# Gated cross-attention and a top-8 routed expert feed-forward over sixteen batches

A Trainium2 kernel in raw Bass, and a series of changes to it. Each change is traced through the code, then its result is given.

The first stage loops over 16 batches of 256 tokens: SP loads rows, PE forms transposes, scores, values and router logits in PSUM, ACT and DVE evacuate and normalise them, and Pool scatters index and coefficient pairs into per-expert slot lists in DRAM. The second stage loops over the 32 routed experts: Pool gathers token rows by slot, PE runs the up and down products on weights and activations split into fp16 pairs, ACT scales each result by its slot coefficient, and Pool adds it into `out`. Buffers such as `slots`, `qs` and `ks` have two halves chosen by `par`, and weight chunks pass through a ring of three. Order between engines comes only from counting semaphores such as `s_full` and `s_free`. `dve_order` and `pool_order` order dependent instructions on one engine, and `stage1` separates the two stages.

## The inputs

The reference program's inputs, by name, type and shape:

~~~text
x: float32 [16, 256, 1024]
ctx_512: float32 [16, 256, 256]
g_xattn: float32 [1]
g_ffn: float32 [1]
L0_ffn_w_cls: float32 [64, 1024]
L0_ffn_bias: float32 [64]
L0_ffn_w_gate_up: float32 [32, 1024, 1024]
L0_ffn_w_down: float32 [32, 512, 1024]
~~~

## The kernel

This version passes the check below. Parts that the changes do not touch are left out, as marked.

~~~python
from contextlib import ExitStack
import concourse.bass as bass
from concourse import mybir
F32 = mybir.dt.float32
F16 = mybir.dt.float16
I32 = mybir.dt.int32
U32 = mybir.dt.uint32
ALU = mybir.AluOpType
ACT = mybir.ActivationFunctionType
AXX = mybir.AxisListType.X
P = 128
D = 32
G = 4
KV = 8
NH = G * KV
S = 256
T2 = S // P
H = NH * D
KB = H // P
NROUTED = 32
NALL = 64
TOPK = 8
CAP = 512
CT = CAP // P
FF = 512
FB = FF // P
ROUTE_SCALE = 1.5
LN_EPS = 1e-5
ROUTE_EPS = 1e-20
XS_SCALE = 64.0
C_SCALE = 16.0
W_SCALE = 256.0
A_SCALE = 32.0
M_SCALE = 32768.0
P_LOG = 12
NO_SLOT = float(1 << 20)
TR_P, TR_R = 12, 6
CHUNKS = FB + 2
WRING = 3
class Tally:
    def __init__(self, engine, sem, base=0):
        self.engine, self.sem, self.base, self.n = engine, sem, base, 0
    def add(self, instruction):
        instruction.then_inc(self.sem, 1)
        self.n += 1
        return self.base + self.n
    def wait(self, value=None):
        self.engine.wait_ge(self.sem, self.base + self.n if value is None else value)
    def close(self, steps):
        assert self.n == steps, (self.n, steps)
def gated_block_kernel(nc, x, ctx_512, g_xattn, g_ffn, w_cls, bias, w_gate_up, w_down, out, nb=16, ne=NROUTED):
# ... lines 52 to 55 left out
    o_rows = out.rearrange("b s h -> (b s) h")
    gu_v = w_gate_up.rearrange("e (k p) (h f) -> e p k h f", p=P, h=2)
    dn_v = w_down.rearrange("e (k p) h -> e p k h", p=P)
    pairs = nc.dram_tensor("pairs", [ntok, 2 * H], F16).ap()
    lists = nc.dram_tensor("lists", [NROUTED * CAP, 2], I32).ap()
    pairs_v = pairs.rearrange("(b t p) h -> b p t h", p=P, t=T2)
    lists_v = lists.rearrange("(e p c) w -> e p (c w)", p=P, c=CT)
    lists_all = lists.rearrange("(p a) w -> p (a w)", p=P)
    with ExitStack() as whole:
        stack = [whole]
        def sb(name, shape, dt=F32):
            return stack[-1].enter_context(nc.sbuf_tensor(name, shape, dt))
        def sem(name):
            return whole.enter_context(nc.semaphore(name))
        psum = whole.enter_context(nc.psum_tensor("psum", [P, 8, 512], F32))
        ident = sb("ident", [P, P], F16)
        spare = sb("spare", [P, 4])
        wraw = sb("wraw", [P, WRING, 2048])
        wpair = sb("wpair", [P, WRING, 2, 2048], F16)
        first = ExitStack()
        stack.append(first)
        x1 = sb("x1", [P, T2, H])
        xr = sb("xr", [P, T2, H])
        xn = sb("xn", [P, T2, H])
# ... lines 80 to 180 left out
        khi_ready = sem("khi_ready")
        kd_ready = sem("kd_ready")
        x_full, x_free = sem("x_full"), sem("x_free")
        s_full, s_free = sem("s_full"), sem("s_free")
        stack_ready = sem("stack_ready")
        mpair_ready = sem("mpair_ready")
        t_full, t_free = sem("t_full"), sem("t_free")
        phi_ready = sem("phi_ready")
        plo_dve, plo_pool = sem("plo_dve"), sem("plo_pool")
        v_full, v_free = sem("v_full"), sem("v_free")
        x2_ready = sem("x2_ready")
        xhi_ready = sem("xhi_ready")
        xs_ready = sem("xs_ready")
# ... lines 194 to 203 left out
        def fills_p(b):
            return 0 if isinstance(b, int) and b == 0 else (TR_P + TR_R) * (b - 1) + TR_P
        def fills_r(b):
            last = isinstance(b, int) and b == nb - 1
            return (TR_P + TR_R) * b + (TR_P if last else 2 * TR_P)
        def fill_q(b, kv):
            return fills_p(b) + 2 + kv + (1 if kv >= 6 else 0)
        def fill_m(b, hf):
            return fills_p(b) + (11 if hf else 8)
        def loops(eng, step):
            step(0, 0, False)
            with eng.Fori(0, (nb - 2) // 2) as i:
                step(2 * i + 1, 1, False)
                step(2 * i + 2, 0, False)
            step(nb - 1, 1, True)
        def loops2(eng, step):
            step(0, 0, False)
            with eng.Fori(0, (ne - 2) // 2) as i:
                step(2 * i + 1, 1, False)
                step(2 * i + 2, 0, False)
            step(ne - 1, 1, True)
        def is_first(b):
            return isinstance(b, int) and b == 0
        block = whole.enter_context(nc.Block())
        @block.sync
        def _(sp):
            sp.dma_start(gates[:, 0:1], g_xattn.rearrange("(a b) -> a b", a=1).to_broadcast([P, 1])).then_inc(small_in, 16)
            sp.dma_start(gates[:, 1:2], g_ffn.rearrange("(a b) -> a b", a=1).to_broadcast([P, 1])).then_inc(small_in, 16)
            sp.dma_start(bias_b[:], bias.rearrange("(a b) -> a b", a=1).to_broadcast([P, NALL])).then_inc(small_in, 16)
            sp.dma_start(wcraw, w_cls).then_inc(small_in, 16)
# ... lines 234 to 237 left out
            def load_next(b):
                sp.wait_ge(qd_ready, b)
                sp.wait_ge(kd_ready, b)
                sp.dma_start(x1[:], x_v[b]).then_inc(x1_in, 16)
                sp.dma_start(cx[:], c_v[b].rearrange("p t (k d) -> p t k d", d=D)).then_inc(cx_in, 16)
            def maxima(b, par):
                for hf in range(2):
                    sp.wait_ge(x_free, fill_m(b, hf) + 1)
                    hs = hf * NH // 2
                    for part in range(2):
                        sp.dma_start(qs[96 + part:97 + part, par, hs:hs + NH // 2, :],
                                     mrow[16 * part:16 * part + 16, hf, :]).then_inc(mrow_in[hf], 16)
            def store(b):
                sp.wait_ge(x2_ready, b + 1)
                sp.dma_start(o_v[b], x2[:]).then_inc(x2_out, 16)
                sp.wait_ge(xs_ready, b + 1)
                sp.dma_start(pairs_v[b], xs[:].rearrange("p t a h -> p t (a h)")).then_inc(pairs_out, 16)
            def step(b, par, last):
                if not is_first(b):
                    store(b - 1)
                    sp.wait_ge(x2_ready, b)
                sp.dma_start(xr[:], x_v[b]).then_inc(xr_in, 16)
                if not last:
                    if not (isinstance(b, int) and b == nb - 2):
                        pass
                    maxima(b + 1, 1 - par)
            load_next_limit = nb
            maxima(0, 0)
            def full_step(b, par, last):
                if not last and not (isinstance(b, int) and b >= load_next_limit - 1):
                    load_next(b + 1)
                step(b, par, last)
            loops(sp, full_step)
            store(nb - 1)
            def weights(e, i):
                r = i % WRING
                n = CHUNKS * e + i
                if not (isinstance(n, int) and n < WRING):
                    sp.wait_ge(wpair_lo, n - WRING + 1)
                if i < FB:
                    for h in range(2):
                        sp.dma_start(wraw[:, r, :].rearrange("p (k h f) -> p k h f", k=KB, h=2)[:, :, h, :],
                                     gu_v[e][:, :, h, i * P:(i + 1) * P]).then_inc(w_in[r], 16)
                else:
                    for h in range(2):
                        sp.dma_start(wraw[:, r, h * 1024:(h + 1) * 1024].rearrange("p (k f) -> p k f", k=FB // 2),
                                     dn_v[e][:, 2 * h:2 * h + 2, (i - FB) * 512:(i - FB + 1) * 512]).then_inc(w_in[r], 16)
            def get_slots(e, par):
                if not (isinstance(e, int) and e < 2):
                    sp.wait_ge(added, 16 * CT * (e - 1))
                sp.dma_start(slots[:, par].rearrange("p c w -> p (c w)"), lists_v[e]).then_inc(slots_in[par], 16)
            for i in range(WRING):
                weights(0, i)
            sp.wait_ge(lists_out, 16 * T2 * TOPK * nb)
            sp.wait_ge(stage1, 4)
            sp.wait_ge(x2_out, 16 * nb)
            sp.wait_ge(pairs_out, 16 * nb)
            get_slots(0, 0)
            def step2(e, par, last):
                if not last:
                    get_slots(e + 1, 1 - par)
                for i in range(WRING, CHUNKS):
                    weights(e, i)
                if not last:
                    for i in range(WRING):
                        weights(e + 1, i)
            loops2(sp, step2)
            sp.wait_ge(added, 16 * CT * ne)
        @block.gpsimd
        def _(pool):
            def const(ins):
                ins.then_inc(pool_order, 1)
                pool_n[0] += 1
                pool.wait_ge(pool_order, pool_n[0])
            pool_n = [0]
            const(pool.iota(empty[:], pattern=[[0, NROUTED * CT], [0, 2]], base=int(NO_SLOT), channel_multiplier=0))
            pool.memset(ident[:], 0.0).then_inc(consts, 1)
            pool.wait_ge(consts, 1)
            const(pool.affine_select(out=ident[:], in_=ident[:], compare_op=ALU.not_equal, fill=1.0, base=0,
# ... lines 317 to 321 left out
                            allow_small_or_imprecise_dtypes=True))
            const(pool.iota(slot0[:], pattern=[[CAP, NROUTED]], base=-int(NO_SLOT), channel_multiplier=0,
                            allow_small_or_imprecise_dtypes=True))
            const(pool.iota(token[:], pattern=[[P, T2], [0, TOPK]], base=0, channel_multiplier=1,
                            allow_small_or_imprecise_dtypes=True))
            const(pool.memset(half[:], -0.5))
            const(pool.memset(spare[:, 3:4], 0.0))
            const(pool.memset(pbias[:], P_LOG * 0.6931471805599453))
            const(pool.memset(carry[:], 0.0))
            const(pool.memset(kd[:], 1.0))
            const(pool.memset(ks[96:98, :, :, :], M_SCALE))
            pool.memset(half[:], -0.5).then_inc(consts, 1)
            pool.wait_ge(consts, 2)
            n0 = pool_n[0]
            def carry_wait(n):
                pool.wait_ge(pool_order, n0 + n)
                pool.tensor_tensor(spare[:, 2:3], spare[:, 3:4], spare[:, 3:4], ALU.mult).then_inc(pool_order, 1)
            def power(which, n):
                pool.wait_ge(var_ready, n)
                pool.tensor_tensor(rstd[:, which], veps[:, which], half[:], ALU.pow).then_inc(rstd_ready, 1)
            def norm1(b):
                power(0, 1 if is_first(b) else 2 * b)
            def norm2(b, last=False):
                power(1, 2 * b + 3 - (1 if last else 0))
# ... lines 346 to 349 left out
                    pool.wait_ge(v_full, 8 * b + kv - 1)
                r = (2 * kv + 1) % 4
                pool.tensor_tensor(plo[:, r], prob[:, 1], phi[:, r], ALU.subtract).then_inc(plo_pool, 1)
            def scatter(b, n0, n1):
                if n0 == 0:
                    pool.wait_ge(entry_ready, b + 1)
                    carry_wait(b)
                for n in range(n0, n1):
                    pool.indirect_dma_start(
                        out=lists, out_offset=bass.IndirectOffsetOnAxis(ap=dest[:, n:n + 1].bitcast(U32), axis=0),
                        in_=entry[:, n, :], in_offset=None, bounds_check=NROUTED * CAP - 1,
                        oob_is_err=False).then_inc(lists_out, 16)
            def step(b, par, last):
                if not is_first(b):
                    norm2(b - 1)
                if not last:
                    norm1(b + 1)
                for kv in range(KV):
                    low_probs(b, kv)
                    if not is_first(b) and kv >= 4:
                        scatter(b - 1, (kv - 4) * 4, (kv - 3) * 4)
# ... lines 371 to 375 left out
            pool.wait_ge(lists_out, 16 * T2 * TOPK * nb)
            pool.memset(slots[:], 0).then_inc(stage1, 1)
            pool.wait_ge(stage1, 4)
            pool.wait_ge(pairs_out, 16 * nb)
            pool.wait_ge(x2_out, 16 * nb)
            pool.memset(xg[:], 0.0).then_inc(pool_order, 1)
            n0 += nb + 1
            pool.wait_ge(pool_order, n0)
            def gather(e, par):
                pool.wait_ge(slots_in[par], 8 * e + 16 if par == 0 else 8 * (e + 1))
                if not is_first(e):
                    pool.wait_ge(gt_full, 8 * e)
                carry_wait(0 if is_first(e) else (CT + 1) * (e - 1) + 1)
                for c in range(CT):
                    pool.indirect_dma_start(
                        out=xg[:, c].rearrange("p a h -> p (a h)"), out_offset=None, in_=pairs,
                        in_offset=bass.IndirectOffsetOnAxis(ap=slots[:, par, c, 0:1].bitcast(U32), axis=0),
                        bounds_check=ntok - 1, oob_is_err=False).then_inc(gathered, 16)
            def add(e, par, last):
                if not is_first(e):
                    pool.wait_ge(added, 16 * CT * e)
                for c in range(CT):
                    pool.wait_ge(y_free, 8 * e + 5 + c)
                    carry_wait((CT + 1) * e + c + (2 if not last else 1))
                    pool.indirect_dma_start(
                        out=o_rows, out_offset=bass.IndirectOffsetOnAxis(ap=slots[:, par, c, 0:1].bitcast(U32), axis=0),
                        in_=ys[:, c, :], in_offset=None, bounds_check=ntok - 1, oob_is_err=False,
                        compute_op=ALU.add).then_inc(added, 16)
            def step2(e, par, last):
                if not last:
                    gather(e + 1, 1 - par)
                add(e, par, last)
            gather(0, 0)
            loops2(pool, step2)
            pool.wait_ge(added, 16 * CT * ne)
        @block.scalar
        def _(act):
            act.wait_ge(small_in, 64)
# ... lines 414 to 416 left out
            def hi_q(b):
                act.wait_ge(nmr_ready, 1 if is_first(b) else 2 * b)
                if not is_first(b):
                    act.wait_ge(x_full, fill_q(b - 1, KV - 1) + 1)
# ... lines 421 to 430 left out
            def hi_x(b, last=False):
                act.wait_ge(nmr_ready, 2 * b + 3 - (1 if last else 0))
                if not is_first(b):
                    act.wait_ge(x_full, fills_r(b - 1) + 4)
                    act.wait_ge(pairs_out, 16 * b)
                for t in range(T2):
                    act.activation(xs[:, t, 0, :], x2[:, t], ACT.Identity, scale=rstd[:, 1, t:t + 1],
                                   bias=nmr[:, 1, t:t + 1]).then_inc(xhi_ready, 1)
            def k_stack(b, par):
                for u in range(2):
                    act.wait_ge(x_full, fills_p(b) + u + 1)
                    act.activation(ks[0:96, par, 4 * u:4 * u + 4, :].rearrange("p k s -> p (k s)"), ps_x16[0:96, :],
                                   ACT.Copy).then_inc(x_free, 1)
            def q_stack(b, par, kv):
                act.wait_ge(x_full, fill_q(b, kv) + 1)
                if kv == 0 and not (isinstance(b, int) and b < 2):
                    act.wait_ge(t_full, 16 * (b - 1))
                act.activation(qs[0:96, par, G * kv:G * kv + G, :].rearrange("p k s -> p (k s)"), ps_x16[0:96, :],
                               ACT.Copy).then_inc(x_free, 1)
            def m_rows(b, hf):
                act.wait_ge(x_full, fill_m(b, hf) + 1)
                if not is_first(b):
                    act.wait_ge(mrow_in[hf], 32 * b)
                act.activation(mrow[:, hf, :], ps_x16[0:32, 0:S], ACT.Copy).then_inc(x_free, 1)
            def x_stack(b):
                for u in range(4):
                    t, part = u // 2, u % 2
                    act.wait_ge(x_full, fills_r(b) + u + 1)
                    act.activation(xt[:, part, t].rearrange("p k s -> p (k s)"), ps_x16[:, :],
                                   ACT.Copy).then_inc(x_free, 1)
            def router_exp(b):
                act.wait_ge(lneg_ready, b + 1)
# ... lines 463 to 465 left out
            def exps(b, kv):
                for tt in range(2):
                    u = 2 * kv + tt
                    n = 16 * b + u
                    act.wait_ge(t_full, n + 1)
                    if not (isinstance(n, int) and n < 2):
                        act.wait_ge(plo_dve if tt == 0 else plo_pool, 8 * b + kv)
# ... lines 473 to 481 left out
            def step(b, par, last):
                for kv in range(KV):
                    exps(b, kv)
                    if kv == 0 and not is_first(b):
                        hi_x(b - 1)
                    if kv == 1 and not last:
                        hi_q(b + 1)
                        hi_k(b + 1, 1 - par)
                    if kv == 1 and not is_first(b):
                        x_stack(b - 1)
                    if kv == 2 and not is_first(b):
                        router_exp(b - 1)
                    if kv == 4 and not last:
                        k_stack(b + 1, 1 - par)
                    if kv == 7 and not last:
                        m_rows(b + 1, 0)
                    if kv >= 4 and not last:
                        q_stack(b + 1, 1 - par, 2 * kv - 8)
                        q_stack(b + 1, 1 - par, 2 * kv - 7)
                if not last:
                    m_rows(b + 1, 1)
# ... lines 503 to 517 left out
            def split_hi(e, i):
# ... lines 519 to 523 left out
                elif not is_first(e):
                    if i == 0:
                        act.wait_ge(gu_full, 2 * FB * e)
                    else:
                        act.wait_ge(y_full, 8 * e - 8 + 4 * i)
                act.activation(wpair[:, r, 0], wraw[:, r], ACT.Copy, scale=W_SCALE).then_inc(wpair_hi, 1)
            def silu(e, j):
                n = FB * e + j
                act.wait_ge(gu_full, 2 * n + 1)
                if not (isinstance(n, int) and n < 2):
                    act.wait_ge(a32_ready, n - 1)
                act.activation(sg[:, j % 2], ps_gu[:, j % 2, 0], ACT.Silu, scale=1.0 / (XS_SCALE * W_SCALE)).then_inc(sg_ready, 1)
            def act_hi(e, j):
                n = FB * e + j
                act.wait_ge(a32_ready, n + 1)
                if not is_first(e) and j == 0:
                    act.wait_ge(y_full, 8 * e)
                act.activation(apair[:, 0, j], a32[:, j % 2], ACT.Copy).then_inc(ahi_ready, 1)
            def y_out(e, par, m):
                n, c = m // CT, m % CT
                act.wait_ge(y_full, 8 * e + m + 1)
                if not is_first(e) and n == 0 and c == 0:
                    act.wait_ge(added, 16 * CT * e)
                act.activation(ys[:, c, n * 512:(n + 1) * 512], ps_y[:, m % 2], ACT.Copy,
                               scale=slots[:, par, c, 1:2].bitcast(F32)).then_inc(y_free, 1)
            def step2(e, par, last):
                act.wait_ge(slots_in[par], 8 * e + 16 if par == 0 else 8 * (e + 1))
                for j in range(FB):
                    if j + 2 < CHUNKS:
                        split_hi(e, j + 2)
                    silu(e, j)
                    act_hi(e, j)
                for m in range(8):
                    if m == 0 and not last:
                        split_hi(e + 1, 0)
                    if m == 4 and not last:
                        split_hi(e + 1, 1)
                    y_out(e, par, m)
# ... lines 562 to 565 left out
        def _(dve):
            setup = Tally(dve, dve_order)
            def link(ins, tally):
                tally.add(ins)
                tally.wait()
            dve.wait_ge(setup_act, 2)
            dve.tensor_scalar(tg_at[:], tgate[:, 0:1], 1.0 / C_SCALE, None, ALU.mult).then_inc(setup_dve, 1)
            dve.tensor_scalar(tg_ff[:], tgate[:, 1:2], ROUTE_SCALE / (A_SCALE * W_SCALE), None, ALU.mult).then_inc(setup_dve, 1)
            dve.scalar_tensor_tensor(out=wcpair[:, 1, :], in0=wcraw, scalar=W_SCALE, in1=wcpair[:, 0, :],
                                     op0=ALU.mult, op1=ALU.subtract).then_inc(setup_dve, 1)
            for u in range(2):
                dve.wait_ge(wc_t, u + 1)
                dve.tensor_copy(wc[:, :, u, :], ps_x16[:, 0:KB * NALL].rearrange("p (k e) -> p k e", k=KB)).then_inc(setup_dve, 1)
            dve.wait_ge(consts, 2)
            dve.wait_ge(setup_dve, 5)
            def carry_wait(tally):
                tally.add(dve.memset(spare[:, 0:1], 0.0))
            def norm_stats(src, which, tally):
                for t in range(T2):
                    for c in range(2):
                        tally.add(dve.bn_stats(stats[:, which, t, c], src[:, t, 512 * c:512 * c + 512]))
                tally.wait()
                carry_wait(tally)
                for t in range(T2):
                    tally.add(dve.bn_aggr(mv[:, which, t], stats[:, which, t]))
                tally.wait()
                scale = XS_SCALE ** -2
                dve.tensor_scalar(veps[:, which], mv[:, which, :, 1], scale, LN_EPS * scale, ALU.mult, ALU.add).then_inc(var_ready, 1)
            def norm_apply(src, which, n, tally):
                dve.wait_ge(rstd_ready, n)
                dve.scalar_tensor_tensor(out=nmr[:, which], in0=mv[:, which, :, 0], scalar=-1.0, in1=rstd[:, which],
                                         op0=ALU.mult, op1=ALU.mult).then_inc(nmr_ready, 1)
                dve.wait_ge(nmr_ready, n)
                for t in range(T2):
# ... lines 600 to 602 left out
            def stats_q(b, tally):
                dve.wait_ge(x1_in, 16 * (b + 1))
                norm_stats(x1, 0, tally)
# ... lines 606 to 616 left out
            def low_k(b, par):
                dve.wait_ge(khi_ready, 2 * b + 2)
                dve.scalar_tensor_tensor(out=kd[:, par, :, :, D:2 * D].rearrange("p t k d -> p (t k) d"),
                                         in0=cx[:].rearrange("p t k d -> p (t k) d"), scalar=C_SCALE,
                                         in1=kd[:, par, :, :, 0:D].rearrange("p t k d -> p (t k) d"),
                                         op0=ALU.mult, op1=ALU.subtract).then_inc(kd_ready, 1)
            def maxima(b, kv):
                for t in range(T2):
                    for pr in range(2):
                        n = 32 * b + 4 * kv + 2 * t + pr
                        dve.wait_ge(s_full, n + 1)
                        if kv == 0 and t == 0 and pr == 0 and not is_first(b):
                            dve.wait_ge(mpair_ready, 2 * b)
                        h = G * kv + 2 * pr
                        dve.tensor_reduce(mx[:, t, h:h + 2], ps_s[:, pr].rearrange("p (h s) -> p h s", h=2),
                                          AXX, ALU.max).then_inc(s_free, 1)
            def max_pairs(b, hf, tally):
                dve.wait_ge(s_free, 32 * b + 16 * (hf + 1))
                if not is_first(b):
                    dve.wait_ge(x_full, fill_m(b - 1, hf) + 1)
                src = mx[:, :, hf * 16:hf * 16 + 16]
                link(dve.tensor_scalar(mpair[:, hf, :, 0, :], src, -1.0 / M_SCALE, None, ALU.mult), tally)
                dve.scalar_tensor_tensor(out=mpair[:, hf, :, 1, :], in0=src, scalar=-1.0 / M_SCALE,
                                         in1=mpair[:, hf, :, 0, :], op0=ALU.mult, op1=ALU.subtract).then_inc(mpair_ready, 1)
            def low_probs(b, kv):
                u = 16 * b + 2 * kv
# ... lines 643 to 647 left out
            def heads_out(b, kv, tally):
                dve.wait_ge(v_full, 8 * b + kv + 1)
                link(dve.reciprocal(recip[:], ps_v[:, :, :, D]), tally)
                dve.tensor_tensor(at[:, :, G * kv:G * kv + G, :], ps_v[:, :, :, 0:D],
                                  recip[:].unsqueeze(3).to_broadcast([P, T2, G, D]), ALU.mult).then_inc(v_free, 1)
            def residual(b, tally, last=False):
                dve.wait_ge(xr_in, 16 * (b + 1))
# ... lines 655 to 658 left out
                dve.scalar_tensor_tensor(out=x2[:].rearrange("p t h -> p (t h)"), in0=at[:].rearrange("p t h d -> p (t h d)"),
                                         scalar=tg_at[:], in1=xr[:].rearrange("p t h -> p (t h)"),
                                         op0=ALU.mult, op1=ALU.add).then_inc(x2_ready, 1)
                dve.wait_ge(x2_ready, b + 1)
                norm_stats(x2, 1, tally)
# ... lines 664 to 671 left out
            def bc(ap, shape):
                return ap.to_broadcast(shape)
            def router_a(b, tally):
                dve.wait_ge(x_full, fills_r(b) + 5)
                dve.tensor_reduce(lg[:], ps_x[:, 0:2 * T2 * NALL].rearrange("p (t a e) -> p t e a", t=T2, a=2),
                                  AXX, ALU.add).then_inc(x_free, 1)
                dve.wait_ge(x_free, fills_r(b) + 5)
                link(dve.tensor_reduce(lmax[:], lg[:], AXX, ALU.max), tally)
                dve.tensor_scalar(lneg[:], lmax[:], -1.0 / (XS_SCALE * W_SCALE), None, ALU.mult).then_inc(lneg_ready, 1)
            def router_b(b, tally):
                dve.wait_ge(lexp_ready, 2 * b + 2)
                link(dve.tensor_reduce(lsum[:], lexp[:], AXX, ALU.add), tally)
                link(dve.reciprocal(lrec[:], lsum[:]), tally)
                link(dve.tensor_tensor(score[:], lexp[:], bc(lrec[:].unsqueeze(2), [P, T2, NALL]), ALU.mult), tally)
                link(dve.tensor_tensor(biased[:], score[:], bc(bias_b[:].unsqueeze(1), [P, T2, NALL]), ALU.add), tally)
                carry_wait(tally)
                for t in range(T2):
                    tally.add(dve.max(top[:, t], biased[:, t]))
                tally.wait()
                carry_wait(tally)
                for t in range(T2):
                    tally.add(dve.max_index(topi[:, t], top[:, t], biased[:, t]))
                    tally.add(dve.match_replace(left[:, t], top[:, t], biased[:, t], -1e30))
                tally.wait()
                dve.tensor_tensor(mask[:], left[:], biased[:], ALU.not_equal).then_inc(mask_ready, 1)
                tally.add(dve.tensor_copy(topf[:], topi[:]))
                dve.wait_ge(mask_ready, b + 1)
                link(dve.tensor_tensor(wsel[:], score[:], mask[:], ALU.mult), tally)
                tally.add(dve.tensor_reduce(wsum[:, :, 0], wsel[:], AXX, ALU.add))
                tally.add(dve.tensor_reduce(wzero[:, :, 0], wsel[:, :, NROUTED:], AXX, ALU.add))
                tally.add(dve.tensor_tensor(hot[:].rearrange("p t k e -> p (t k) e"),
                                            bc(iota_e[:].unsqueeze(1), [P, T2 * TOPK, NROUTED]),
                                            bc(topf[:].rearrange("p t k -> p (t k)").unsqueeze(2), [P, T2 * TOPK, NROUTED]),
                                            ALU.is_equal))
                tally.wait()
                link(dve.tensor_scalar(wsum[:], wsum[:], ROUTE_EPS, None, ALU.add), tally)
                link(dve.reciprocal(wrec[:], wsum[:]), tally)
                link(dve.tensor_tensor(wzero[:], wzero[:], wrec[:], ALU.mult), tally)
                link(dve.tensor_scalar(wzero[:], wzero[:], ROUTE_SCALE, 1.0, ALU.mult, ALU.add), tally)
                link(dve.scalar_tensor_tensor(out=wfac[:, :, 0], in0=wzero[:, :, 0], scalar=tg_ff[:], in1=wrec[:, :, 0],
                                              op0=ALU.mult, op1=ALU.mult), tally)
                link(dve.tensor_tensor(coef[:], wsel[:, :, 0:NROUTED], bc(wfac[:], [P, T2, NROUTED]), ALU.mult), tally)
            def router_c(b, tally):
                dve.wait_ge(x_full, fills_r(b) + 6)
                px = ps_x[:, 0:3 * NROUTED].rearrange("p (t e) -> p t e", t=3)
                link(dve.tensor_tensor(pos[:], px[:, 0:2], bc(carry[:].unsqueeze(1), [P, T2, NROUTED]), ALU.add), tally)
                dve.tensor_tensor(carry[:], px[:, 2], carry[:], ALU.add).then_inc(x_free, 1)
                link(dve.tensor_tensor(place[:], pos[:], bc(slot0[:].unsqueeze(1), [P, T2, NROUTED]), ALU.add), tally)
                link(dve.scalar_tensor_tensor(out=place[:], in0=pos[:], scalar=float(CAP), in1=place[:],
                                              op0=ALU.is_lt, op1=ALU.mult), tally)
                for w, src in ((0, place), (1, coef)):
                    for t in range(T2):
                        tally.add(dve.tensor_tensor(pick[:, w, t], hot[:, t], bc(src[:, t].unsqueeze(1), [P, TOPK, NROUTED]), ALU.mult))
                tally.wait()
                link(dve.tensor_reduce(picked[:], pick[:].rearrange("p w t k e -> p w (t k) e"), AXX, ALU.add), tally)
                if not is_first(b):
                    dve.wait_ge(lists_out, 16 * T2 * TOPK * b)
                tally.add(dve.tensor_scalar(dest[:], picked[:, 0], NO_SLOT, None, ALU.add))
                tally.add(dve.tensor_copy(entry[:, :, 1].bitcast(F32), picked[:, 1]))
                link(dve.tensor_copy(entry[:, :, 0], token[:].rearrange("p t k -> p (t k)")), tally)
                dve.tensor_scalar(token[:], token[:], float(S), None, ALU.add).then_inc(entry_ready, 1)
                dve.wait_ge(entry_ready, b + 1)
            N_RES, N_LOWX, N_RA, N_RB, N_RC = 7, 3, 1, 23, 11
            N_R = N_RES + N_LOWX + N_RA + N_RB + N_RC
            N_P = 7 + 3 + 2
            N_V = KV
            def orders(b):
                if is_first(b):
                    return N_P
                return N_P + (N_P + N_V) + (N_P + N_V + N_R) * (b - 1)
            def step(b, par, last):
                tally = Tally(dve, dve_order, orders(b))
                for kv in range(KV):
                    if kv == 0 and not is_first(b):
                        residual(b - 1, tally)
                    low_probs(b, kv)
                    if kv == 0 and not is_first(b):
                        low_x(b - 1, tally)
                    if kv == 0 and not last:
                        stats_q(b + 1, tally)
                    if kv == 1 and not last:
                        low_q(b + 1, tally)
                        low_k(b + 1, 1 - par)
                    if kv > 0:
                        heads_out(b, kv - 1, tally)
                    if kv == 2 and not is_first(b):
                        router_a(b - 1, tally)
                    if kv == 3 and not is_first(b):
                        router_b(b - 1, tally)
                    if kv == 4 and not is_first(b):
                        router_c(b - 1, tally)
                    if kv >= 4 and not last:
                        maxima(b + 1, 2 * kv - 8)
                        maxima(b + 1, 2 * kv - 7)
                    if kv == 6 and not last:
                        max_pairs(b + 1, 0, tally)
                if not last:
                    max_pairs(b + 1, 1, tally)
                heads_out(b, KV - 1, tally)
                tally.close((0 if last else N_P) + N_V + (0 if is_first(b) else N_R))
            tally = Tally(dve, dve_order, 0)
            stats_q(0, tally)
            low_q(0, tally)
            low_k(0, 0)
# ... lines 776 to 782 left out
            tally = Tally(dve, dve_order, orders(nb - 1) + N_V + N_R)
            residual(nb - 1, tally)
            low_x(nb - 1, tally, True)
            router_a(nb - 1, tally)
            router_b(nb - 1, tally)
            router_c(nb - 1, tally)
            dve.tensor_copy(lmax[:], lneg[:]).then_inc(stage1, 1)
            dve.wait_ge(stage1, 4)
            def split_lo(e, i):
                n = CHUNKS * e + i
                r = i % WRING
                dve.wait_ge(wpair_hi, n + 1)
                dve.scalar_tensor_tensor(out=wpair[:, r, 1], in0=wraw[:, r], scalar=W_SCALE, in1=wpair[:, r, 0],
                                         op0=ALU.mult, op1=ALU.subtract).then_inc(wpair_lo, 1)
            def take_t(e, par, u):
                c, part = u // 2, u % 2
# ... lines 799 to 801 left out
            def gate_up(e, j):
# ... lines 803 to 807 left out
                dve.scalar_tensor_tensor(out=a32[:, j % 2], in0=ps_gu[:, j % 2, 1],
                                         scalar=A_SCALE / (XS_SCALE * W_SCALE), in1=sg[:, j % 2],
                                         op0=ALU.mult, op1=ALU.mult).then_inc(a32_ready, 1)
            def act_lo(e, j):
                n = FB * e + j
                dve.wait_ge(ahi_ready, n + 1)
                dve.tensor_tensor(apair[:, 1, j], a32[:, j % 2], apair[:, 0, j], ALU.subtract).then_inc(alo_ready, 1)
            def step2(e, par, last):
                for j in range(FB):
                    if j + 2 < CHUNKS:
                        split_lo(e, j + 2)
                    gate_up(e, j)
                    act_lo(e, j)
                if not last:
                    for u in range(8):
                        take_t(e + 1, 1 - par, u)
                    split_lo(e + 1, 0)
                    split_lo(e + 1, 1)
# ... lines 826 to 831 left out
        def _(pe):
# ... lines 833 to 835 left out
            for u in range(2):
                if u:
                    pe.wait_ge(setup_dve, 4)
                for k in range(KB):
                    mm = pe.transpose(ps_x16[:, k * NALL:(k + 1) * NALL], wcpair[:, u, k * P:(k + 1) * P], ident[0:NALL, 0:NALL])
                mm.then_inc(wc_t, 1)
            pe.wait_ge(setup_dve, 5)
            def take_bank(n):
                if not (isinstance(n, int) and n == 0):
                    pe.wait_ge(x_free, n)
            def k_transpose(b, par):
                pe.wait_ge(kd_ready, b + 1)
# ... lines 848 to 920 left out
            def logits(b):
                take_bank(fills_r(b) + 4)
                for t in range(T2):
                    for part in range(2):
                        for k in range(KB):
                            mm = pe.matmul(ps_x[:, t * 2 * NALL:(t + 1) * 2 * NALL], xt[:, part, t, k, :],
                                           wc[:, k].rearrange("p a e -> p (a e)"), start=(part == 0 and k == 0),
                                           stop=(part == 1 and k == KB - 1))
                mm.then_inc(x_full, 1)
            def counts(b):
                pe.wait_ge(mask_ready, b + 1)
# ... lines 932 to 937 left out
                pe.matmul(ps_x[:, 2 * n:3 * n], ones[:], m0, start=True, stop=False)
                pe.matmul(ps_x[:, 2 * n:3 * n], ones[:], m1, start=False, stop=True).then_inc(x_full, 1)
            def step(b, par, last):
                for kv in range(KV):
                    scores_t(b, par, kv)
                    if kv == 1 and not is_first(b):
                        x_transpose(b - 1, range(4))
                    if kv == 2 and not is_first(b):
                        logits(b - 1)
                    if kv > 0:
                        values(b, par, kv - 1)
                    if kv == 4 and not is_first(b):
                        counts(b - 1)
                    if kv == 4 and not last:
                        k_transpose(b + 1, 1 - par)
                    if kv >= 4 and not last:
                        if kv == 7:
                            m_transpose(b + 1, 0)
                        q_transpose(b + 1, 2 * kv - 8)
                        scores(b + 1, 1 - par, 2 * kv - 8)
                        q_transpose(b + 1, 2 * kv - 7)
                        scores(b + 1, 1 - par, 2 * kv - 7)
                values(b, par, KV - 1)
                if not last:
                    m_transpose(b + 1, 1)
# ... lines 963 to 972 left out
            counts(nb - 1)
            pe.wait_ge(x_free, fills_r(nb - 1) + 6)
            pe.transpose(ps_x16[0:32, 0:P], ident[:, 0:32], ident[:]).then_inc(stage1, 1)
            pe.wait_ge(stage1, 4)
            def t_rows(e, us):
                for u in us:
                    c, part = u // 2, u % 2
                    if u == 0:
                        pe.wait_ge(gathered, 16 * CT * (e + 1))
                    n = 8 * e + u
                    if not (isinstance(n, int) and n < 2):
                        pe.wait_ge(gt_free, n - 1)
                    for k in range(KB):
                        mm = pe.transpose(ps_g16[u % 2][:, k * P:(k + 1) * P], xg[:, c, part, k * P:(k + 1) * P], ident[:])
                    mm.then_inc(gt_full, 1)
            TERMS = ((0, 0), (0, 1), (1, 0))
            def up(e, par, j):
                n = FB * e + j
                pe.wait_ge(wpair_lo, CHUNKS * e + j + 1)
                if not (isinstance(n, int) and n < 2):
                    pe.wait_ge(a32_ready, n - 1)
                w = wpair[:, j % WRING].rearrange("p a (k h f) -> p a k h f", k=KB, h=2)
                for h in range(2):
                    for k in range(KB):
                        for a, c in TERMS:
                            mm = pe.matmul(ps_gu[:, j % 2, h], w[:, a, k, h, :], xgt[:, par, c, k, :],
                                           start=(k == 0 and (a, c) == (0, 0)), stop=(k == KB - 1 and a == 1))
                    mm.then_inc(gu_full, 1)
            def down(e, n2):
                i = FB + n2
                pe.wait_ge(wpair_lo, CHUNKS * e + i + 1)
                pe.wait_ge(alo_ready, FB * (e + 1))
                w = wpair[:, i % WRING].rearrange("p a (k h) -> p a k h", k=FB)
                for c in range(CT):
                    m = CT * n2 + c
                    n = 8 * e + m
                    if not (isinstance(n, int) and n < 2):
                        pe.wait_ge(y_free, n - 1)
                    for k in range(FB):
                        for a, o in ((0, 0), (1, 0), (0, 1)):
                            mm = pe.matmul(ps_y[:, m % 2], apair[:, o, k, c * P:(c + 1) * P], w[:, a, k, :],
                                           start=(k == 0 and (a, o) == (0, 0)), stop=(k == FB - 1 and o == 1))
                    mm.then_inc(y_full, 1)
            def step2(e, par, last):
                for j in range(FB):
                    up(e, par, j)
                if not last:
                    t_rows(e + 1, range(8))
                for n2 in range(2):
                    down(e, n2)
            t_rows(0, range(8))
            pe.wait_ge(gt_free, 8)
            loops2(pe, step2)
_INS = ['x', 'ctx_512', 'g_xattn', 'g_ffn', 'L0_ffn_w_cls', 'L0_ffn_bias', 'L0_ffn_w_gate_up', 'L0_ffn_w_down']
_OUTS = [((16, 256, 1024), 'float32')]
def kernel(**inputs):
# ... lines 1029 to 1034 left out
    for name in _INS:
        a = _np.ascontiguousarray(inputs[name])
        arrays[f"in_{name}_dram"] = a
        args.append(nc.dram_tensor(f"in_{name}_dram", a.shape, _mybir.dt.from_np(a.dtype), kind="ExternalInput").ap())
    for i, (shape, dtype) in enumerate(_OUTS):
        dt = _mybir.dt.from_np(_np.dtype(dtype))
        args.append(nc.dram_tensor(f"out_{i}_dram", shape, dt, kind="ExternalOutput").ap())
# ... lines 1042 to 1045 left out
~~~

## The check

Each version is built for the chip and then run in the instruction-level simulator with its race detector on. The run must end, and the outputs must be finite and agree with the reference within bounds. A version can fail by a data race (a PSUM bank conflict among them), a semaphore race, a deadlock, NaN or inf, wrong values, a read of memory that it has not written, or a refusal by the build. The simulator fills memory that was never written with NaN and refuses most reads of bytes that still belong to an earlier tile.

## Change 1, to the kernel above

~~~diff
--- before.py
+++ after.py
@@ -70,6 +70,7 @@
         psum = whole.enter_context(nc.psum_tensor("psum", [P, 8, 512], F32))
         ident = sb("ident", [P, P], F16)
         spare = sb("spare", [P, 4])
+        filled = sb("filled", [1, NROUTED], I32)
         wraw = sb("wraw", [P, WRING, 2048])
         wpair = sb("wpair", [P, WRING, 2, 2048], F16)
         first = ExitStack()
@@ -786,7 +787,8 @@
             router_a(nb - 1, tally)
             router_b(nb - 1, tally)
             router_c(nb - 1, tally)
-            dve.tensor_copy(lmax[:], lneg[:]).then_inc(stage1, 1)
+            dve.wait_ge(x_free, fills_r(nb - 1) + 6)
+            dve.tensor_copy(filled[:], carry[0:1, :]).then_inc(stage1, 1)
             dve.wait_ge(stage1, 4)
             def split_lo(e, i):
                 n = CHUNKS * e + i
@@ -986,7 +988,7 @@
                         mm = pe.transpose(ps_g16[u % 2][:, k * P:(k + 1) * P], xg[:, c, part, k * P:(k + 1) * P], ident[:])
                     mm.then_inc(gt_full, 1)
             TERMS = ((0, 0), (0, 1), (1, 0))
-            def up(e, par, j):
+            def up(e, par, j, nt):
                 n = FB * e + j
                 pe.wait_ge(wpair_lo, CHUNKS * e + j + 1)
                 if not (isinstance(n, int) and n < 2):
@@ -995,10 +997,10 @@
                 for h in range(2):
                     for k in range(KB):
                         for a, c in TERMS:
-                            mm = pe.matmul(ps_gu[:, j % 2, h], w[:, a, k, h, :], xgt[:, par, c, k, :],
+                            mm = pe.matmul(ps_gu[:, j % 2, h, 0:nt * P], w[:, a, k, h, :], xgt[:, par, c, k, 0:nt * P],
                                            start=(k == 0 and (a, c) == (0, 0)), stop=(k == KB - 1 and a == 1))
                     mm.then_inc(gu_full, 1)
-            def down(e, n2):
+            def down(e, n2, nt):
                 i = FB + n2
                 pe.wait_ge(wpair_lo, CHUNKS * e + i + 1)
                 pe.wait_ge(alo_ready, FB * (e + 1))
@@ -1008,18 +1010,36 @@
                     n = 8 * e + m
                     if not (isinstance(n, int) and n < 2):
                         pe.wait_ge(y_free, n - 1)
+                    if c >= nt:
+                        pe.matmul(ps_y[:, m % 2, 0:2], ident[:], ident[:, 0:2], start=True, stop=True).then_inc(y_full, 1)
+                        continue
                     for k in range(FB):
                         for a, o in ((0, 0), (1, 0), (0, 1)):
                             mm = pe.matmul(ps_y[:, m % 2], apair[:, o, k, c * P:(c + 1) * P], w[:, a, k, :],
                                            start=(k == 0 and (a, o) == (0, 0)), stop=(k == FB - 1 and o == 1))
                     mm.then_inc(y_full, 1)
-            def step2(e, par, last):
+            def products(e, par, last, nt):
                 for j in range(FB):
-                    up(e, par, j)
+                    up(e, par, j, nt)
                 if not last:
                     t_rows(e + 1, range(8))
                 for n2 in range(2):
-                    down(e, n2)
+                    down(e, n2, nt)
+            def step2(e, par, last):
+                if is_first(e):
+                    products(e, par, last, CT)
+                    return
+                n = pe.value_load(filled[0:1, bass.ds(e, 1)], min_val=0, max_val=ntok)
+                with pe.If(n < 2 * P + 1):
+                    with pe.If(n < P + 1):
+                        products(e, par, last, 1)
+                    with pe.Else():
+                        products(e, par, last, 2)
+                with pe.Else():
+                    with pe.If(n < 3 * P + 1):
+                        products(e, par, last, 3)
+                    with pe.Else():
+                        products(e, par, last, 4)
             t_rows(0, range(8))
             pe.wait_ge(gt_free, 8)
             loops2(pe, step2)
~~~

The change copies the final `carry` row into a new `filled` buffer, and has PE load each expert's count from it after the first and issue `up` and `down` for only `nt` token tiles. Two things are to be checked: whether every occupied slot of an expert lies in a tile `c < nt` under the layout of `lists_v`, and whether the skipped parts of `ps_gu` and `ps_y` hold written, finite values when read.

`router_c` builds `dest` as `CAP * e + pos`, with `pos` counted on from `carry`, so an expert with n entries occupies slots 0 to n - 1. `lists_v` is still `"(e p c) w -> e p (c w)"` with `c=CT`, which puts slot s at partition s // 4 of tile s % 4. With 100 entries, partitions 0 to 24 of all four tiles are occupied, yet `n < P + 1` selects `nt` = 1. Only every fourth entry lies in a computed tile.

The first expert runs `products(e, par, last, CT)` and writes all 512 columns of every `ps_gu` and `ps_y` bank in use. Later, narrower matmuls leave the remaining columns alone, and the PSUM page of the Trainium skill states that unwritten bytes keep their old data. `silu` and `y_out` therefore read finite but stale numbers.

Stale rows are harmless only in empty slots. For an occupied slot in a tile `c >= nt`, `y_out` scales old `ps_y` contents by a real coefficient from `slots[:, par, c, 1:2]`, and `add` accumulates them into that token's output row. Every expert after the first with 2 to 384 entries corrupts `out` this way.

Verdict: it gives wrong values.

Result: the version gave wrong values.

~~~text
output 0 (16, 256, 1024): relative error 4.237e-02 (under 2e-2 is asked for); farthest at (1, 103, 617): 0.9688385128974915 for 1.687865972518921
~~~

## Change 2, to the kernel above

~~~diff
--- before.py
+++ after.py
@@ -69,7 +69,6 @@
             return whole.enter_context(nc.semaphore(name))
         psum = whole.enter_context(nc.psum_tensor("psum", [P, 8, 512], F32))
         ident = sb("ident", [P, P], F16)
-        spare = sb("spare", [P, 4])
         wraw = sb("wraw", [P, WRING, 2048])
         wpair = sb("wpair", [P, WRING, 2, 2048], F16)
         first = ExitStack()
@@ -243,6 +242,8 @@
             def maxima(b, par):
                 for hf in range(2):
                     sp.wait_ge(x_free, fill_m(b, hf) + 1)
+                    if not is_first(b) and not (isinstance(b, int) and b < 2):
+                        sp.wait_ge(t_full, 16 * (b - 1))
                     hs = hf * NH // 2
                     for part in range(2):
                         sp.dma_start(qs[96 + part:97 + part, par, hs:hs + NH // 2, :],
@@ -325,17 +326,12 @@
             const(pool.iota(token[:], pattern=[[P, T2], [0, TOPK]], base=0, channel_multiplier=1,
                             allow_small_or_imprecise_dtypes=True))
             const(pool.memset(half[:], -0.5))
-            const(pool.memset(spare[:, 3:4], 0.0))
             const(pool.memset(pbias[:], P_LOG * 0.6931471805599453))
             const(pool.memset(carry[:], 0.0))
             const(pool.memset(kd[:], 1.0))
             const(pool.memset(ks[96:98, :, :, :], M_SCALE))
             pool.memset(half[:], -0.5).then_inc(consts, 1)
             pool.wait_ge(consts, 2)
-            n0 = pool_n[0]
-            def carry_wait(n):
-                pool.wait_ge(pool_order, n0 + n)
-                pool.tensor_tensor(spare[:, 2:3], spare[:, 3:4], spare[:, 3:4], ALU.mult).then_inc(pool_order, 1)
             def power(which, n):
                 pool.wait_ge(var_ready, n)
                 pool.tensor_tensor(rstd[:, which], veps[:, which], half[:], ALU.pow).then_inc(rstd_ready, 1)
@@ -353,7 +349,6 @@
             def scatter(b, n0, n1):
                 if n0 == 0:
                     pool.wait_ge(entry_ready, b + 1)
-                    carry_wait(b)
                 for n in range(n0, n1):
                     pool.indirect_dma_start(
                         out=lists, out_offset=bass.IndirectOffsetOnAxis(ap=dest[:, n:n + 1].bitcast(U32), axis=0),
@@ -379,24 +374,21 @@
             pool.wait_ge(pairs_out, 16 * nb)
             pool.wait_ge(x2_out, 16 * nb)
             pool.memset(xg[:], 0.0).then_inc(pool_order, 1)
-            n0 += nb + 1
-            pool.wait_ge(pool_order, n0)
+            pool.wait_ge(pool_order, pool_n[0] + 1)
             def gather(e, par):
                 pool.wait_ge(slots_in[par], 8 * e + 16 if par == 0 else 8 * (e + 1))
                 if not is_first(e):
                     pool.wait_ge(gt_full, 8 * e)
-                carry_wait(0 if is_first(e) else (CT + 1) * (e - 1) + 1)
                 for c in range(CT):
                     pool.indirect_dma_start(
                         out=xg[:, c].rearrange("p a h -> p (a h)"), out_offset=None, in_=pairs,
                         in_offset=bass.IndirectOffsetOnAxis(ap=slots[:, par, c, 0:1].bitcast(U32), axis=0),
                         bounds_check=ntok - 1, oob_is_err=False).then_inc(gathered, 16)
-            def add(e, par, last):
+            def add(e, par):
                 if not is_first(e):
                     pool.wait_ge(added, 16 * CT * e)
                 for c in range(CT):
                     pool.wait_ge(y_free, 8 * e + 5 + c)
-                    carry_wait((CT + 1) * e + c + (2 if not last else 1))
                     pool.indirect_dma_start(
                         out=o_rows, out_offset=bass.IndirectOffsetOnAxis(ap=slots[:, par, c, 0:1].bitcast(U32), axis=0),
                         in_=ys[:, c, :], in_offset=None, bounds_check=ntok - 1, oob_is_err=False,
@@ -404,7 +396,7 @@
             def step2(e, par, last):
                 if not last:
                     gather(e + 1, 1 - par)
-                add(e, par, last)
+                add(e, par)
             gather(0, 0)
             loops2(pool, step2)
             pool.wait_ge(added, 16 * CT * ne)
@@ -578,14 +570,11 @@
                 dve.tensor_copy(wc[:, :, u, :], ps_x16[:, 0:KB * NALL].rearrange("p (k e) -> p k e", k=KB)).then_inc(setup_dve, 1)
             dve.wait_ge(consts, 2)
             dve.wait_ge(setup_dve, 5)
-            def carry_wait(tally):
-                tally.add(dve.memset(spare[:, 0:1], 0.0))
             def norm_stats(src, which, tally):
                 for t in range(T2):
                     for c in range(2):
                         tally.add(dve.bn_stats(stats[:, which, t, c], src[:, t, 512 * c:512 * c + 512]))
                 tally.wait()
-                carry_wait(tally)
                 for t in range(T2):
                     tally.add(dve.bn_aggr(mv[:, which, t], stats[:, which, t]))
                 tally.wait()
@@ -684,11 +673,9 @@
                 link(dve.reciprocal(lrec[:], lsum[:]), tally)
                 link(dve.tensor_tensor(score[:], lexp[:], bc(lrec[:].unsqueeze(2), [P, T2, NALL]), ALU.mult), tally)
                 link(dve.tensor_tensor(biased[:], score[:], bc(bias_b[:].unsqueeze(1), [P, T2, NALL]), ALU.add), tally)
-                carry_wait(tally)
                 for t in range(T2):
                     tally.add(dve.max(top[:, t], biased[:, t]))
                 tally.wait()
-                carry_wait(tally)
                 for t in range(T2):
                     tally.add(dve.max_index(topi[:, t], top[:, t], biased[:, t]))
                     tally.add(dve.match_replace(left[:, t], top[:, t], biased[:, t], -1e30))
@@ -731,9 +718,9 @@
                 link(dve.tensor_copy(entry[:, :, 0], token[:].rearrange("p t k -> p (t k)")), tally)
                 dve.tensor_scalar(token[:], token[:], float(S), None, ALU.add).then_inc(entry_ready, 1)
                 dve.wait_ge(entry_ready, b + 1)
-            N_RES, N_LOWX, N_RA, N_RB, N_RC = 7, 3, 1, 23, 11
+            N_RES, N_LOWX, N_RA, N_RB, N_RC = 6, 3, 1, 21, 11
             N_R = N_RES + N_LOWX + N_RA + N_RB + N_RC
-            N_P = 7 + 3 + 2
+            N_P = 6 + 3 + 2
             N_V = KV
             def orders(b):
                 if is_first(b):
@@ -766,6 +753,7 @@
                     if kv == 6 and not last:
                         max_pairs(b + 1, 0, tally)
                 if not last:
+                    maxima(b + 1, 7)
                     max_pairs(b + 1, 1, tally)
                 heads_out(b, KV - 1, tally)
                 tally.close((0 if last else N_P) + N_V + (0 if is_first(b) else N_R))
~~~

The change removes `spare` and both `carry_wait` helpers, lowers the order counts to match, adds a `t_full` wait in SP's `maxima`, and adds a `maxima(b + 1, 7)` call before the last `max_pairs`. Two things are to be checked: whether each consumer behind a removed `carry_wait` still waits for its producer, and whether each `s_free` increment matches one fill of `ps_s` that PE counts on.

`scatter` still waits for `entry_ready`, which DVE raises after a `link` has waited for `dest` and `entry`. `gather` waits for `slots_in` and `gt_full`, and `add` waits for `y_free` at `8 * e + 5 + c`, the second half of row tile c. On DVE a `tally.wait()` still precedes every removed call. The counts fit: `norm_stats` now adds 4 + 2 = 6, and `router_b` loses two, giving 21.

In step 0 at `kv` = 7, DVE already runs `maxima(b + 1, 6)` and `maxima(b + 1, 7)`. The new line runs `maxima(1, 7)` again directly afterwards. Its four reduces write `mx[:, t, 28:30]` and `mx[:, t, 30:32]` a second time, behind the same `s_full` waits of 61 to 64. Those count PE fills, and each was already met before its own reduce among the first four ran. Completion of the first `t` = 1 reduces shows only in `s_free`, which DVE does not wait on until `max_pairs`. The second write to `mx` is unordered against the first.

There is a second fault: 36 increments of `s_free` for 32 fills, so thresholds of later batches pass at least four early. Those belong to step 1, after the double write of step 0.

Verdict: it fails with a data race.

Result: the version failed with a data race.

~~~text
RaceCondition: Single-core race (core 0)
WRITE(mx) without proper synchronization with prior op WRITE(mx) which is DVE instruction #122, but this WRITE is only synchronized with DVE instructions through #121.
Prior Instruction I-2453 : DVE TensorReduce wait:S[s_full]>=63 out=[dt.float32@mx_set+60:[[64, 128], [1, 2]]] in=[dt.float32@psum_set:[[4096, 128], [256, 2], [1, 256]]] op=AluOpType.max axis=AxisListType.X  update:S[s_free]++1
Current Instruction I-2461 : DVE TensorReduce wait:S[s_full]>=63 out=[dt.float32@mx_set+60:[[64, 128], [1, 2]]] in=[dt.float32@psum_set:[[4096, 128], [256, 2], [1, 256]]] op=AluOpType.max axis=AxisListType.X  update:S[s_free]++1
~~~

## Change 3, to the kernel above

~~~diff
--- before.py
+++ after.py
@@ -59,7 +59,7 @@
     pairs = nc.dram_tensor("pairs", [ntok, 2 * H], F16).ap()
     lists = nc.dram_tensor("lists", [NROUTED * CAP, 2], I32).ap()
     pairs_v = pairs.rearrange("(b t p) h -> b p t h", p=P, t=T2)
-    lists_v = lists.rearrange("(e p c) w -> e p (c w)", p=P, c=CT)
+    lists_v = lists.rearrange("(e c p) w -> e p c w", p=P, c=CT)
     lists_all = lists.rearrange("(p a) w -> p (a w)", p=P)
     with ExitStack() as whole:
         stack = [whole]
@@ -70,6 +70,7 @@
         psum = whole.enter_context(nc.psum_tensor("psum", [P, 8, 512], F32))
         ident = sb("ident", [P, P], F16)
         spare = sb("spare", [P, 4])
+        filled = sb("filled", [1, NROUTED], I32)
         wraw = sb("wraw", [P, WRING, 2048])
         wpair = sb("wpair", [P, WRING, 2, 2048], F16)
         first = ExitStack()
@@ -285,7 +286,7 @@
             def get_slots(e, par):
                 if not (isinstance(e, int) and e < 2):
                     sp.wait_ge(added, 16 * CT * (e - 1))
-                sp.dma_start(slots[:, par].rearrange("p c w -> p (c w)"), lists_v[e]).then_inc(slots_in[par], 16)
+                sp.dma_start(slots[:, par], lists_v[e]).then_inc(slots_in[par], 16)
             for i in range(WRING):
                 weights(0, i)
             sp.wait_ge(lists_out, 16 * T2 * TOPK * nb)
@@ -986,7 +987,7 @@
                         mm = pe.transpose(ps_g16[u % 2][:, k * P:(k + 1) * P], xg[:, c, part, k * P:(k + 1) * P], ident[:])
                     mm.then_inc(gt_full, 1)
             TERMS = ((0, 0), (0, 1), (1, 0))
-            def up(e, par, j):
+            def up(e, par, j, nt):
                 n = FB * e + j
                 pe.wait_ge(wpair_lo, CHUNKS * e + j + 1)
                 if not (isinstance(n, int) and n < 2):
@@ -995,10 +996,10 @@
                 for h in range(2):
                     for k in range(KB):
                         for a, c in TERMS:
-                            mm = pe.matmul(ps_gu[:, j % 2, h], w[:, a, k, h, :], xgt[:, par, c, k, :],
+                            mm = pe.matmul(ps_gu[:, j % 2, h, 0:nt * P], w[:, a, k, h, :], xgt[:, par, c, k, 0:nt * P],
                                            start=(k == 0 and (a, c) == (0, 0)), stop=(k == KB - 1 and a == 1))
                     mm.then_inc(gu_full, 1)
-            def down(e, n2):
+            def down(e, n2, nt):
                 i = FB + n2
                 pe.wait_ge(wpair_lo, CHUNKS * e + i + 1)
                 pe.wait_ge(alo_ready, FB * (e + 1))
@@ -1008,18 +1009,36 @@
                     n = 8 * e + m
                     if not (isinstance(n, int) and n < 2):
                         pe.wait_ge(y_free, n - 1)
+                    if c >= nt:
+                        pe.matmul(ps_y[:, m % 2, 0:2], ident[:], ident[:, 0:2], start=True, stop=True).then_inc(y_full, 1)
+                        continue
                     for k in range(FB):
                         for a, o in ((0, 0), (1, 0), (0, 1)):
                             mm = pe.matmul(ps_y[:, m % 2], apair[:, o, k, c * P:(c + 1) * P], w[:, a, k, :],
                                            start=(k == 0 and (a, o) == (0, 0)), stop=(k == FB - 1 and o == 1))
                     mm.then_inc(y_full, 1)
-            def step2(e, par, last):
+            def products(e, par, last, nt):
                 for j in range(FB):
-                    up(e, par, j)
+                    up(e, par, j, nt)
                 if not last:
                     t_rows(e + 1, range(8))
                 for n2 in range(2):
-                    down(e, n2)
+                    down(e, n2, nt)
+            def step2(e, par, last):
+                if is_first(e):
+                    products(e, par, last, CT)
+                    return
+                n = pe.value_load(filled[0:1, bass.ds(e, 1)], min_val=0, max_val=ntok)
+                with pe.If(n < 2 * P + 1):
+                    with pe.If(n < P + 1):
+                        products(e, par, last, 1)
+                    with pe.Else():
+                        products(e, par, last, 2)
+                with pe.Else():
+                    with pe.If(n < 3 * P + 1):
+                        products(e, par, last, 3)
+                    with pe.Else():
+                        products(e, par, last, 4)
             t_rows(0, range(8))
             pe.wait_ge(gt_free, 8)
             loops2(pe, step2)
~~~

The change lays `lists_v` out as `(e c p)`, loads `slots` in that shape, declares `filled`, and has PE branch on a count loaded from it to limit `up` and `down` to `nt` token tiles. Two things are to be checked: whether an expert's occupied slots all lie in tiles `c < nt`, and whether `filled` holds each expert's count before PE's `value_load` reads it.

`router_c` sets `dest` to `CAP * e + pos`, and `lists_v` now reads `"(e c p) w -> e p c w"`. Slot s therefore sits in tile s // 128 at partition s % 128. A count of up to 128 selects `nt` = 1, up to 256 selects 2, up to 384 selects 3, and anything larger selects 4. Every occupied slot lies in a tile `c < nt`, so the layout holds.

`filled` is a new name, allocated by `sb("filled", [1, NROUTED], I32)`. Its only other appearance in the diff is PE's `pe.value_load(filled[0:1, bass.ds(e, 1)], min_val=0, max_val=ntok)`. At the end of the first stage DVE still runs `dve.tensor_copy(lmax[:], lneg[:]).then_inc(stage1, 1)`, which orders the stages but carries no counts. The totals stay in `carry` and no instruction moves them to `filled`.

Expert 0 returns before the load, so the first read is at e = 1, the first trip of the loop in `loops2`. PE there reads bytes of `filled` that nothing has written. On a chip the branch would follow whatever SBUF held, so tiles could be skipped at random.

Verdict: it reads memory that it has not written, or goes out of bounds.

Result: the version read memory that it had not written, or went out of bounds.

~~~text
RuntimeError: Attempt to read data for sbuf tensor filled (id: 8) accessed memory that's uninitialized
~~~

## Change 4, to the kernel above

~~~diff
--- before.py
+++ after.py
@@ -243,6 +243,8 @@
             def maxima(b, par):
                 for hf in range(2):
                     sp.wait_ge(x_free, fill_m(b, hf) + 1)
+                    if not is_first(b) and not (isinstance(b, int) and b < 2):
+                        sp.wait_ge(t_full, 16 * (b - 1))
                     hs = hf * NH // 2
                     for part in range(2):
                         sp.dma_start(qs[96 + part:97 + part, par, hs:hs + NH // 2, :],
@@ -325,7 +327,6 @@
             const(pool.iota(token[:], pattern=[[P, T2], [0, TOPK]], base=0, channel_multiplier=1,
                             allow_small_or_imprecise_dtypes=True))
             const(pool.memset(half[:], -0.5))
-            const(pool.memset(spare[:, 3:4], 0.0))
             const(pool.memset(pbias[:], P_LOG * 0.6931471805599453))
             const(pool.memset(carry[:], 0.0))
             const(pool.memset(kd[:], 1.0))
~~~

The change adds a `t_full` wait to SP's `maxima` before the `qs` row loads, and removes the Pool memset of `spare[:, 3:4]`. Two things are to be checked: whether the `t_full` count that SP waits for can always be reached without PE needing those same loads first, and whether every byte of `spare` that Pool's `carry_wait` reads has been written.

PE's `step` issues all `scores_t` calls of batch b - 1 before it begins batch b, and `exps` counts 16 `t_full` increments per batch. SP's `maxima(b + 1)` asks for `16 * b`, the batches through b - 1. Before that it waits on `x_free` for `m_transpose(b + 1, 0)` or later, which PE reaches at `kv` = 7 of step b. The `qs` rows for batches b - 1 and b were loaded in earlier SP steps, so the count needs none of the loads behind the wait.

Pool's `carry_wait` is unchanged and runs `pool.tensor_tensor(spare[:, 2:3], spare[:, 3:4], spare[:, 3:4], ALU.mult)`. The other printed writes to `spare` are this instruction's own column 2 and DVE's memset of column 0. The removed memset was what filled column 3. `n0` follows `pool_n[0]`, so the wait itself is met.

Step 0 skips `scatter`. In step 1, at `kv` = 4, `scatter(0, 0, 4)` passes `entry_ready` and calls `carry_wait(0)`, which reads column 3 of `spare` unwritten. Only the simulator's rule is broken: no printed line reads the product in column 2, so a chip's output would not change.

Verdict: it reads memory that it has not written, or goes out of bounds.

Result: the version read memory that it had not written, or went out of bounds.

~~~text
RuntimeError: Attempt to read data for sbuf tensor spare (id: 7) accessed memory that's uninitialized
~~~

## Change 5, to the kernel above

~~~diff
--- before.py
+++ after.py
@@ -59,7 +59,7 @@
     pairs = nc.dram_tensor("pairs", [ntok, 2 * H], F16).ap()
     lists = nc.dram_tensor("lists", [NROUTED * CAP, 2], I32).ap()
     pairs_v = pairs.rearrange("(b t p) h -> b p t h", p=P, t=T2)
-    lists_v = lists.rearrange("(e p c) w -> e p (c w)", p=P, c=CT)
+    lists_v = lists.rearrange("(e c p) w -> e p c w", p=P, c=CT)
     lists_all = lists.rearrange("(p a) w -> p (a w)", p=P)
     with ExitStack() as whole:
         stack = [whole]
~~~

The change redefines `lists_v` with the slot order `(e c p)` and separate `c` and `w` dimensions, and leaves the DMA in `get_slots` as it was. Two things are to be checked: whether the new assignment of slots to partitions and tiles is consistent for `gather`, `y_out` and `add`, and whether the shape of `lists_v[e]` matches the flattened `slots` destination that `dma_start` receives.

`lists_v[e]` now maps partition p and tile c to slot 128c + p, where the version it starts from used 4p + c. Both cover the expert's 512 slots exactly once. `scatter` writes `lists` directly through `dest`, so the entries themselves do not move. `gather` brings the row named by `slots[:, par, c, 0:1]` into partition p of `xg[:, c]`, `y_out` scales row p of tile c by `slots[:, par, c, 1:2]`, and `add` uses the same index again. All three address one (p, c), and `down` computes all four tiles, so which tile holds an entry is immaterial.

The source has the shape 128 by 4 by 2 and the destination 128 by 8, each 1024 words with 128 leading. SP's `maxima` already gives `dma_start` a two-dimensional `mrow` source for a three-dimensional `qs` destination, so unequal rank alone is not refused, and the counts agree here too.

Elements pair in order: within partition p, source element (c, w) is number 2c + w, and the flattened `slots` word 2c + w is `slots[p, par, c, w]`. The source is strided in DRAM, but the transfer remains one DMA adding 16, so the `slots_in` waits still hold.

Verdict: it passes the check.

Result: the version passed the check.
